# A change to a kernel

A Trainium2 kernel in raw Bass. Each change is traced through the code before it is run; then its result is given, and at the end why.

## The inputs

The reference program's inputs, by name, type and shape:

~~~text
x: float32 [128, 64, 1024]
itok_B_8_3872: int32 [128]
L0_cond_log_dt: float32 [64]
L0_cond_C: float32 [64, 64, 2]
L0_cond_log_A_real: float32 [64, 64]
L0_cond_A_imag: float32 [64, 64]
L0_cond_D: float32 [64]
L0_ffn_route_w: float32 [8, 1024]
L0_ffn_A: float32 [8, 16, 1024]
L0_ffn_Bw: float32 [8, 1024, 16]
~~~

## The kernel

This version passes the check below.

~~~python
import concourse.bass as bass
import numpy as np
from concourse import mybir
from contextlib import ExitStack
F32 = mybir.dt.float32
F32R = mybir.dt.float32r
I32 = mybir.dt.int32
ALU = mybir.AluOpType
ACT = mybir.ActivationFunctionType
AX = mybir.AxisListType
P = 128
ROUND = 12582912.0
TURN = 6.283185
def conv_ffn_kernel(nc, x, lens, log_dt, Cw, log_A_real, A_imag, D, route_w, Aw, Bw, out):
    B, H, L = x.shape
    N = A_imag.shape[1]
    E, R, _ = Aw.shape
    ER = E * R
    NB = L // P
    NE = NB // 2
    Q = 2 * P
    NS = NE - 1
    NW = ER + E
    HALF = L // 2
    G16 = 16
    assert B == P and 2 * N == P and ER == P and HALF == 512 and H % 8 == 0
    ctx = ExitStack()
    with ctx:
        def sb(name, shape, dt=F32):
            return ctx.enter_context(nc.sbuf_tensor(name, shape, dt))
        def bank(name):
            return ctx.enter_context(nc.psum_tensor(name, [P, 512], F32))
        def sem(name):
            return ctx.enter_context(nc.semaphore(name))
        ident = sb("ident", [P, P])
        twin = sb("twin", [P, P])
        egrid = sb("egrid", [P, Q])
        grid16 = sb("grid16", [P, G16])
        desc = sb("desc", [P, E])
        quarter = sb("quarter", [P, 1])
        posn = sb("posn", [P, NB])
        lens_i = sb("lens_i", [P, P], I32)
        lens_f = sb("lens_f", [P, P])
        mask = sb("mask", [P, 2, NE, P])
        zeros = sb("zeros", [1, P])
        Dcol = sb("Dcol", [P, H])
        route_nat = sb("route_nat", [E, L])
        A_nat = sb("A_nat", [P, L])
        B_nat = sb("B_nat", [P, NB, ER])
        Wt = sb("Wt", [P, NB, NW])
        Bw_hi = sb("Bw_hi", [P, L], F32R)
        Bw_lo = sb("Bw_lo", [P, L], F32R)
        logs = sb("logs", [H, N + 1])
        A_im = sb("A_im", [H, N])
        C_nat = sb("C_nat", [H, N, 2])
        V, VH, VL, RHO = range(4)
        LR, M0, M1, BR, CK = range(5)
        pack1 = sb("pack1", [H, 4, 2, N])
        pack2 = sb("pack2", [H, 5, 2, N])
        tab1 = sb("tab1", [P, 4, H])
        tab2 = sb("tab2", [P, 5, H])
        RHO_PARTS = [(0, H // 8), (H // 8, 3 * H // 8), (H // 2, H // 2)]
        rho16 = sb("rho16", [P, H, G16])
        magP = sb("magP", [P, H, G16])
        magQ = sb("magQ", [P, H, G16])
        ex = sb("ex", [H, 5, 2 * N])
        exps = sb("exps", [H, N + 1])
        w = sb("w", [H, N])
        w12 = sb("w12", [H, N], F32R)
        w2 = sb("w2", [H, N])
        v12 = sb("v12", [H, N], F32R)
        em1 = sb("em1", [H, N])
        sq = sb("sq", [H, 2, N])
        den = sb("den", [H, N])
        rden = sb("rden", [H, N])
        err = sb("err", [H, N])
        turns_of = sb("turns_of", [H, 2, N])
        Lm1 = sb("Lm1", [H, 2, N])
        Lre = sb("Lre", [H, N])
        prod = sb("prod", [H, 2, 2, N])
        cprod = sb("cprod", [H, 2, 2, N])
        Craw = sb("Craw", [H, 2, N])
        CA = sb("CA", [H, 2, N])
        warm = sb("warm", [P, 1])
        phase = sb("phase", [H, 2, N])
        rr = sb("rr", [H, 2 * N])
        er = sb("er", [H, 2 * N])
        sine = sb("sine", [H, 2, N])
        sine_half = sb("sine_half", [H, 2, N])
        cm1 = sb("cm1", [H, 2, N])
        xt = [sb(f"xt{s}", [P, L]) for s in range(4)]
        Xhi = [sb(f"Xhi{s}", [P, 2, HALF], F32R) for s in range(2)]
        Xlo = [sb(f"Xlo{s}", [P, 2, HALF], F32R) for s in range(2)]
        xeven = sb("xeven", [P, HALF])
        turns_h = [sb(f"turns_h{s}", [P, Q]) for s in range(2)]
        turns_t = [sb(f"turns_t{s}", [P, Q]) for s in range(2)]
        whole = [sb(f"whole{s}", [P, Q]) for s in range(2)]
        frac1 = [sb(f"frac1_{s}", [P, Q]) for s in range(2)]
        frac2 = sb("frac2", [P, Q])
        fraction = [sb(f"fraction{s}", [P, Q]) for s in range(2)]
        wave = [sb(f"wave_{s}", [P, Q]) for s in range(2)]
        wave1 = sb("wave1", [P, Q])
        Grev = [sb(f"Grev{s}", [P, Q]) for s in range(2)]
        Ghi = [sb(f"Ghi{s}", [P, Q], F32R) for s in range(4)]
        Glo = [sb(f"Glo{s}", [P, Q], F32R) for s in range(4)]
        Mx = [sb(f"Mx{s}", [P, P + 1]) for s in range(2)]
        kcol = [sb(f"kcol{s}", [P, 2]) for s in range(2)]
        krow = [sb(f"krow{s}", [2, P]) for s in range(2)]
        Bhi = [sb(f"Bhi{s}", [P, 2, P], F32R) for s in range(2)]
        Blo = [sb(f"Blo{s}", [P, 2, P], F32R) for s in range(2)]
        Traw = [sb(f"Traw{s}", [P, Q]) for s in range(2)]
        Thi = [sb(f"Thi{s}", [P, 2, P], F32R) for s in range(2)]
        Tlo = [sb(f"Tlo{s}", [P, 2, P], F32R) for s in range(2)]
        Sf = [sb(f"Sf{s}", [P, NS * P]) for s in range(2)]
        brought = sb("brought", [P, P])
        Shi = [sb(f"Shi{s}", [P, NS * P], F32R) for s in range(2)]
        Slo = [sb(f"Slo{s}", [P, NS * P], F32R) for s in range(2)]
        Y = sb("Y", [P, 2, NE, P])
        top = sb("top", [P, 1])
        rank = sb("rank", [P, E])
        best = sb("best", [P, 1])
        gate = sb("gate", [P, E])
        wh = sb("wh", [P, ER])
        whi = [sb(f"whi{s}", [P, P], F32R) for s in range(2)]
        wlo = [sb(f"wlo{s}", [P, P], F32R) for s in range(2)]
        ost = [sb(f"ost{s}", [P, L]) for s in range(2)]
        kdram = nc.dram_tensor("kdram", [2, P + Q], F32, kind="Internal").ap()
        psX = [bank("psXe"), bank("psXo")]
        psY = [bank("psYe"), bank("psYo")]
        psS = bank("psS")
        psZ = bank("psZ")
        psO = [bank("psO0"), bank("psO1")]
        psB = psO[0][:, :].rearrange("p (j w) -> p j w", j=2)[:, :, 0:P + 1]
        psWh = psZ[:, 256:256 + P]
        def psK(h):
            return psX[h.n][0:2, 0:P] if h.n < 2 else psZ[0:2, 384:384 + P]
        in_logs = sem("in_logs")
        in_par = sem("in_par")
        in_len = sem("in_len")
        in_D = sem("in_D")
        in_rw = sem("in_rw")
        in_A = sem("in_A")
        in_B = sem("in_B")
        pad_done = sem("pad_done")
        consts = sem("consts")
        cols_set = sem("cols_set")
        zero_row = sem("zero_row")
        v_set = sem("v_set")
        phases_done = sem("phases_done")
        sines_done = sem("sines_done")
        pack1_done = sem("pack1_done")
        pack2_done = sem("pack2_done")
        exps_set = sem("exps_set")
        den_set = sem("den_set")
        rden_set = sem("rden_set")
        ca_set = sem("ca_set")
        g_set = sem("g_set")
        tabs_turned = sem("tabs_turned")
        tab_done = sem("tab_done")
        rho_done = sem("rho_done")
        mag_done = sem("mag_done")
        mask_done = sem("mask_done")
        w_turned = sem("w_turned")
        w_done = sem("w_done")
        b_turned = sem("b_turned")
        bhi_set = sem("bhi_set")
        blo_set = sem("blo_set")
        x_in = [sem(f"x_in{s}") for s in range(4)]
        k_out = [sem(f"k_out{s}") for s in range(2)]
        t_in = [sem(f"t_in{s}") for s in range(2)]
        o_out = [sem(f"o_out{s}") for s in range(2)]
        turns_done = sem("turns_done")
        whole_done = sem("whole_done")
        frac1_done = sem("frac1_done")
        frac2_done = sem("frac2_done")
        frac_done = sem("frac_done")
        wave_done = sem("wave_done")
        wave1_done = sem("wave1_done")
        grev_done = sem("grev_done")
        ghi_done = sem("ghi_done")
        glo_done = sem("glo_done")
        mx_done = sem("mx_done")
        b_mm = sem("b_mm")
        kcol_done = sem("kcol_done")
        k_turned = sem("k_turned")
        krow_done = sem("krow_done")
        bhi_done = sem("bhi_done")
        blo_done = sem("blo_done")
        thi_done = sem("thi_done")
        tlo_done = sem("tlo_done")
        xt_done = sem("xt_done")
        xhi_done = sem("xhi_done")
        xeven_done = sem("xeven_done")
        xlo_even = sem("xlo_even")
        xlo_odd = sem("xlo_odd")
        s_mm = sem("s_mm")
        s0_copied = sem("s0_copied")
        brought_done = sem("brought_done")
        s_carried = sem("s_carried")
        shi_done = sem("shi_done")
        slo_done = sem("slo_done")
        y_mm = sem("y_mm")
        y_masked = sem("y_masked")
        z_mm = sem("z_mm")
        top_done = sem("top_done")
        rank_done = sem("rank_done")
        best_done = sem("best_done")
        gate_done = sem("gate_done")
        wh_done = sem("wh_done")
        wh_turned = sem("wh_turned")
        whi_done = sem("whi_done")
        wlo_done = sem("wlo_done")
        up_mm = sem("up_mm")
        added = sem("added")
        block = ctx.enter_context(nc.Block())
        class Head:
            def __init__(self, n):
                self.n = n
                self.half = n // 2
                self.quarter = n // 4
                self.s2 = n % 2
                self.s4 = n % 4
                self.there = 0 <= n < H
        def is_head(h, *numbers):
            return h.n in numbers
        def exponents(eng, start, n):
            heads = slice(start, start + n)
            eng.tensor_tensor(rho16[:, heads, :],
                              tab1[:, RHO, heads].rearrange("p (h a) -> p h a", a=1).to_broadcast([P, n, G16]),
                              grid16[:, :].rearrange("p (a g) -> p a g", a=1).to_broadcast([P, n, G16]),
                              ALU.mult).then_inc(rho_done, 1)
        def need(eng, s, count):
            if count > 0:
                eng.wait_ge(s, count)
        def run_steps(step):
            for i in range(H + 1):
                step(lambda d, i=i: Head(i + d))
        def col(t, h):
            return t[:, h.n:h.n + 1]
        def eo(t, j):
            return t[:, j, :]
        @block.sync
        def _(sp):
            sp.dma_start(logs[:, 0:N], log_A_real).then_inc(in_logs, 16)
            sp.dma_start(A_im[:, :], A_imag).then_inc(in_par, 16)
            sp.dma_start(C_nat[:, :, :], Cw).then_inc(in_par, 16)
            def head_rows(t, h):
                return bass.AP(t.tensor, h.n * L, [[H * L, P], [1, L]])
            def load_x(h):
                need(sp, added, (h.n - 3) * 2)
                sp.dma_start(xt[h.s4][:, :], head_rows(x, h)).then_inc(x_in[h.s4], 16)
            def write_kernel(h):
                need(sp, krow_done, h.n + 1)
                need(sp, t_in[h.s2], h.half * 16)
                sp.dma_start(bass.AP(kdram.tensor, h.s2 * (P + Q), [[P, 2], [1, P]]),
                             krow[h.s2][:, :]).then_inc(k_out[h.s2], 16)
            def skew_kernel(h):
                need(sp, thi_done, h.n - 1)
                need(sp, tlo_done, h.n - 1)
                need(sp, k_out[h.s2], h.half * 16 + 16)
                sp.dma_start(Traw[h.s2][:, :],
                             bass.AP(kdram.tensor, h.s2 * (P + Q), [[1, P], [1, Q]])
                             ).then_inc(t_in[h.s2], 16)
            def store_half(h, j):
                need(sp, added, h.n * 2 + j + 1)
                half = slice(j * 512, (j + 1) * 512)
                sp.dma_start(bass.AP(out.tensor, h.n * L + j * 512, [[H * L, P], [1, 512]]),
                             ost[h.s2][:, half]).then_inc(o_out[h.s2], 16)
            def step(head):
                if head(2).there:
                    load_x(head(2))
                    write_kernel(head(2))
                    skew_kernel(head(2))
            load_x(Head(0))
            sp.dma_start(A_nat[:, :], Aw.rearrange("e r d -> (e r) d")).then_inc(in_A, 16)
            sp.dma_start(route_nat[:, :], route_w).then_inc(in_rw, 16)
            sp.wait_ge(zero_row, 2)
            sp.dma_start(Dcol[P - 1:P, :], D.rearrange("(a h) -> a h", a=1)).then_inc(in_D, 16)
            for s in range(2):
                sp.dma_start(kdram[s:s + 1, Q:Q + P], zeros[:, :]).then_inc(pad_done, 16)
            with nc.allow_non_contiguous_dma(reason="expert rows of 16"):
                for e in range(E):
                    sp.dma_start(B_nat[:, :, e * R:(e + 1) * R],
                                 Bw[e].rearrange("(j p) r -> p j r", p=P)).then_inc(in_B, 16)
            sp.dma_start(lens_i[:, :], lens.partition_broadcast(P)).then_inc(in_len, 16)
            load_x(Head(1))
            sp.wait_ge(pad_done, 32)
            for n in range(2):
                write_kernel(Head(n))
                skew_kernel(Head(n))
            run_steps(step)
            for j in range(2):
                store_half(Head(H - 1), j)
            for s in range(2):
                sp.wait_ge(o_out[s], 16 * (H // 2 + s))
                sp.wait_ge(k_out[s], 16 * (H // 2))
                sp.wait_ge(t_in[s], 16 * (H // 2))
        @block.gpsimd
        def _(pool):
            pool.memset(zeros[:, :], 0.0).then_inc(zero_row, 1)
            pool.memset(Dcol[:, :], 0.0).then_inc(zero_row, 1)
            pool.memset(ident[:, :], 0.0).then_inc(consts, 1)
            pool.memset(twin[:, :], 0.0).then_inc(consts, 1)
            pool.iota(egrid[:, :], pattern=[[-1, Q]], base=Q - 1, channel_multiplier=0,
                      allow_small_or_imprecise_dtypes=True).then_inc(consts, 1)
            pool.iota(grid16[:, :], pattern=[[-1, G16]], base=G16 - 1, channel_multiplier=0,
                      allow_small_or_imprecise_dtypes=True).then_inc(consts, 1)
            pool.iota(desc[:, :], pattern=[[-1, E]], base=E, channel_multiplier=0,
                      allow_small_or_imprecise_dtypes=True).then_inc(consts, 1)
            pool.iota(posn[:, :], pattern=[[P, NB]], base=0, channel_multiplier=1,
                      allow_small_or_imprecise_dtypes=True).then_inc(consts, 1)
            pool.wait_ge(consts, 6)
            pool.affine_select(out=ident[:, :], in_=ident[:, :], compare_op=ALU.not_equal, fill=1.0,
                               base=0, pattern=[[-1, P]], channel_multiplier=1).then_inc(consts, 1)
            pool.affine_select(out=twin[:, :], in_=twin[:, :], compare_op=ALU.not_equal, fill=1.0,
                               base=N, pattern=[[-1, P]], channel_multiplier=1).then_inc(consts, 1)
            pool.wait_ge(consts, 8)
            pool.affine_select(out=twin[:, :], in_=twin[:, :], compare_op=ALU.not_equal, fill=1.0,
                               base=-N, pattern=[[-1, P]], channel_multiplier=1).then_inc(consts, 1)
            pool.wait_ge(consts, 9)
            pool.affine_select(out=twin[:, :], in_=twin[:, :], compare_op=ALU.not_equal, fill=1.0,
                               base=0, pattern=[[-1, P]], channel_multiplier=1).then_inc(consts, 1)
            ar, Ai = exps[:, 0:N], A_im[:, :]
            C_parts = C_nat[:, :, :].rearrange("h n c -> h c n")
            def over(t):
                return t.rearrange("h (a n) -> h a n", a=1).to_broadcast([H, 2, N])
            pool.wait_ge(in_par, 32)
            pool.tensor_tensor(sq[:, 1, :], Ai, Ai, ALU.mult).then_inc(g_set, 1)
            pool.tensor_tensor(cprod[:, 1, :, :], C_parts, over(Ai), ALU.mult).then_inc(g_set, 1)
            pool.wait_ge(exps_set, 1)
            pool.tensor_tensor(sq[:, 0, :], ar, ar, ALU.mult).then_inc(g_set, 1)
            pool.wait_ge(g_set, 3)
            pool.tensor_tensor(den[:, :], sq[:, 0, :], sq[:, 1, :], ALU.add).then_inc(den_set, 1)
            pool.tensor_tensor(cprod[:, 0, :, :], C_parts, over(ar), ALU.mult).then_inc(g_set, 1)
            pool.wait_ge(g_set, 4)
            pool.tensor_tensor(Craw[:, 0, :], cprod[:, 0, 0, :], cprod[:, 1, 1, :], ALU.subtract).then_inc(g_set, 1)
            pool.tensor_tensor(Craw[:, 1, :], cprod[:, 0, 1, :], cprod[:, 1, 0, :], ALU.add).then_inc(g_set, 1)
            pool.wait_ge(g_set, 6)
            pool.wait_ge(tab_done, 1)
            exponents(pool, *RHO_PARTS[1])
            pool.wait_ge(rden_set, 2)
            pool.tensor_tensor(CA[:, :, :], Craw[:, :, :], over(rden[:, :]), ALU.mult).then_inc(ca_set, 1)
            exponents(pool, *RHO_PARTS[2])
            def turn_parts(h):
                need(pool, whole_done, h.n + 1)
                need(pool, frac2_done, h.n - 1)
                pool.tensor_tensor(frac1[h.s2][:, :], whole[h.s2][:, :], turns_h[h.s2][:, :],
                                   ALU.subtract).then_inc(frac1_done, 1)
            def g_table(h):
                need(pool, wave_done, h.n + 1)
                need(pool, grev_done, h.n)
                pool.tensor_tensor(
                    wave1[:, :].rearrange("p (a b) -> p a b", b=G16),
                    wave[h.s2][:, :].rearrange("p (a b) -> p a b", b=G16),
                    magP[:, h.n:h.n + 1, :].rearrange("p a (b c) -> p (a b) c", c=1)
                    .to_broadcast([P, G16, G16]), ALU.mult).then_inc(wave1_done, 1)
                need(pool, wave1_done, h.n + 1)
                need(pool, b_mm, h.n - 1)
                need(pool, ghi_done, h.n - 1)
                need(pool, glo_done, h.n - 1)
                pool.tensor_tensor(
                    Grev[h.s2][:, :].rearrange("p (a b) -> p a b", b=G16),
                    wave1[:, :].rearrange("p (a b) -> p a b", b=G16),
                    magQ[:, h.n:h.n + 1, :].to_broadcast([P, G16, G16]),
                    ALU.mult).then_inc(grev_done, 1)
            def g_lo(h):
                need(pool, ghi_done, h.n + 1)
                need(pool, y_mm, (h.n - 3) * 2)
                pool.tensor_tensor(Glo[h.s4][:, :], Grev[h.s2][:, ::-1], Ghi[h.s4][:, :].bitcast(F32),
                                   ALU.subtract).then_inc(glo_done, 1)
            def t_lo(h):
                need(pool, thi_done, h.n + 1)
                need(pool, y_mm, (h.n - 1) * 2)
                pool.tensor_tensor(Tlo[h.s2][:, :, :].rearrange("p a b -> p (a b)"), Traw[h.s2][:, ::-1],
                                   Thi[h.s2][:, :, :].rearrange("p a b -> p (a b)").bitcast(F32),
                                   ALU.subtract).then_inc(tlo_done, 1)
            def x_lo(h):
                need(pool, xeven_done, h.n + 1)
                need(pool, y_mm, (h.n - 1) * 2)
                pool.tensor_tensor(Xlo[h.s2][:, 0, :], xeven[:, :], Xhi[h.s2][:, 0, :].bitcast(F32),
                                   ALU.subtract).then_inc(xlo_even, 1)
            def s_lo(h):
                need(pool, shi_done, h.n + 1)
                need(pool, y_mm, (h.n - 1) * 2)
                pool.tensor_tensor(Slo[h.s2][:, :], Sf[h.s2][:, :], Shi[h.s2][:, :].bitcast(F32),
                                   ALU.subtract).then_inc(slo_done, 1)
            def step(head):
                if head(0).there and not is_head(head(0), 0):
                    s_lo(head(0))
                if head(1).there:
                    x_lo(head(1))
                if head(3).there:
                    g_table(head(3))
                if head(1).there:
                    t_lo(head(1))
                if head(3).there:
                    g_lo(head(3))
                if head(4).there:
                    turn_parts(head(4))
            first = [Head(n) for n in range(4)]
            turn_parts(first[0])
            x_lo(first[0])
            pool.wait_ge(mag_done, 2)
            g_table(first[0])
            turn_parts(first[1])
            g_table(first[1])
            g_lo(first[0])
            turn_parts(first[2])
            g_lo(first[1])
            t_lo(first[0])
            g_table(first[2])
            s_lo(first[0])
            turn_parts(first[3])
            g_lo(first[2])
            run_steps(step)
        @block.scalar
        def _(act):
            with nc.allow_non_contiguous_dma(reason="64 numbers"):
                act.dma_start(logs[:, N:N + 1], log_dt.rearrange("(h a) -> h a", a=1)).then_inc(in_logs, 16)
            act.wait_ge(cols_set, 2)
            act.activation(warm[:, :], quarter[:, :], ACT.Sin)
            def turns(h):
                need(act, frac1_done, h.n - 1)
                need(act, whole_done, h.n - 1)
                act.activation(turns_h[h.s2][:, :], egrid[:, :], ACT.Identity,
                               scale=col(tab1[:, VH, :], h), bias=quarter[:, :]).then_inc(turns_done, 1)
                act.activation(turns_t[h.s2][:, :], egrid[:, :], ACT.Identity,
                               scale=col(tab1[:, V, :], h), bias=quarter[:, :]).then_inc(turns_done, 1)
            def sines(h):
                need(act, frac_done, h.n + 1)
                need(act, wave1_done, h.n - 1)
                act.activation(wave[h.s2][:, :], fraction[h.s2][:, :], ACT.Sin, scale=TURN).then_inc(wave_done, 1)
            def g_hi(h):
                need(act, grev_done, h.n + 1)
                need(act, y_mm, (h.n - 3) * 2)
                act.activation(Ghi[h.s4][:, :], Grev[h.s2][:, ::-1], ACT.Copy).then_inc(ghi_done, 1)
            def m_matrix(h):
                need(act, b_mm, h.n - 1)
                for j, table in enumerate((M0, M1)):
                    act.activation(Mx[h.s2][:, j * N:(j + 1) * N], twin[:, j * N:(j + 1) * N], ACT.Copy,
                                   scale=col(tab2[:, table, :], h)).then_inc(mx_done, 1)
                act.activation(Mx[h.s2][:, P:P + 1], col(tab2[:, CK, :], h), ACT.Copy).then_inc(mx_done, 1)
            def b_hi(h):
                need(act, b_mm, h.n + 1)
                need(act, k_turned, h.n - 1)
                act.activation(kcol[h.s2][:, 0:1], psB[:, 0, P:P + 1], ACT.Copy).then_inc(kcol_done, 1)
                act.activation(kcol[h.s2][:, 1:2], psB[:, 1, P:P + 1], ACT.Identity,
                               bias=Dcol[:, h.n:h.n + 1]).then_inc(kcol_done, 1)
                need(act, s_mm, h.n - 1)
                act.activation(Bhi[h.s2][:, :, :], psB[:, :, 0:P], ACT.Copy).then_inc(bhi_done, 1)
            def k_row(h):
                need(act, k_turned, h.n + 1)
                need(act, wh_turned, h.n - 2)
                need(act, k_out[h.s2], h.half * 16)
                act.activation(krow[h.s2][:, :], psK(h), ACT.Copy).then_inc(krow_done, 1)
            def t_hi(h):
                need(act, t_in[h.s2], h.half * 16 + 16)
                need(act, y_mm, (h.n - 1) * 2)
                act.activation(Thi[h.s2][:, :, :].rearrange("p a b -> p (a b)"), Traw[h.s2][:, ::-1],
                               ACT.Copy).then_inc(thi_done, 1)
            def x_hi(h, j):
                need(act, xt_done, h.n * 2 + j + 1)
                need(act, y_mm, (h.n - 1) * 2)
                act.activation(eo(Xhi[h.s2], j), psX[j][:, :], ACT.Copy).then_inc(xhi_done, 1)
            def x_even(h):
                need(act, xlo_even, h.n)
                act.activation(xeven[:, :], psX[0][:, :], ACT.Copy).then_inc(xeven_done, 1)
            def store(h):
                need(act, added, h.n * 2 + 2)
                act.dma_start(bass.AP(out.tensor, h.n * L, [[H * L, P], [1, L]]),
                              ost[h.s2][:, :]).then_inc(o_out[h.s2], 16)
            def first_state(h):
                need(act, s_mm, h.n + 1)
                need(act, shi_done, h.n - 1)
                need(act, slo_done, h.n - 1)
                act.activation(Sf[h.s2][:, 0:P], psS[:, 0:P], ACT.Copy).then_inc(s0_copied, 1)
            def s_hi(h):
                need(act, s_carried, h.n * 2 + 2)
                need(act, y_mm, (h.n - 1) * 2)
                act.activation(Shi[h.s2][:, :], Sf[h.s2][:, :], ACT.Copy).then_inc(shi_done, 1)
            def w_hi(h):
                need(act, wh_turned, h.n + 1)
                need(act, up_mm, (h.n - 1) * 2)
                act.activation(whi[h.s2][:, :], psWh, ACT.Copy).then_inc(whi_done, 1)
            def step(head):
                if head(0).there and not is_head(head(0), 0):
                    first_state(head(0))
                if head(4).there:
                    turns(head(4))
                if head(3).there:
                    m_matrix(head(3))
                if head(-2).there:
                    store(head(-2))
                if head(1).there and not is_head(head(0), 0):
                    x_hi(head(1), 0)
                    x_hi(head(1), 1)
                if head(0).there and not is_head(head(0), 0):
                    s_hi(head(0))
                if head(1).there and not is_head(head(0), 0):
                    x_even(head(1))
                if head(2).there:
                    b_hi(head(2))
                if head(3).there:
                    sines(head(3))
                if head(2).there:
                    k_row(head(2))
                if head(1).there:
                    t_hi(head(1))
                if head(-1).there:
                    w_hi(head(-1))
                if head(3).there:
                    g_hi(head(3))
            first = [Head(n) for n in range(4)]
            x_hi(first[0], 0)
            x_hi(first[0], 1)
            x_even(first[0])
            act.wait_ge(tabs_turned, 1)
            act.activation(tab1[:, :, :], psY[0][:, 0:4 * H].rearrange("p (t h) -> p t h", h=H),
                           ACT.Copy).then_inc(tab_done, 1)
            act.wait_ge(phases_done, 1)
            act.activation(sine[:, :, :], phase[:, :, :], ACT.Sin, scale=TURN).then_inc(sines_done, 1)
            act.activation(sine_half[:, :, :], phase[:, :, :], ACT.Sin, scale=TURN / 2).then_inc(sines_done, 1)
            act.wait_ge(consts, 10)
            act.wait_ge(tab_done, 1)
            turns(first[0])
            act.wait_ge(rho_done, 3)
            act.activation(magP[:, :, :], rho16[:, :, :], ACT.Exp, scale=float(G16)).then_inc(mag_done, 1)
            act.activation(magQ[:, :, :], rho16[:, :, :], ACT.Exp).then_inc(mag_done, 1)
            sines(first[0])
            act.wait_ge(tabs_turned, 2)
            act.activation(tab2[:, :, :], psY[1][:, 0:5 * H].rearrange("p (t h) -> p t h", h=H),
                           ACT.Copy).then_inc(tab_done, 1)
            act.wait_ge(tab_done, 2)
            m_matrix(first[0])
            turns(first[1])
            m_matrix(first[1])
            act.wait_ge(in_D, 16)
            b_hi(first[0])
            k_row(first[0])
            sines(first[1])
            turns(first[2])
            g_hi(first[0])
            b_hi(first[1])
            k_row(first[1])
            g_hi(first[1])
            for j in range(2):
                act.wait_ge(b_turned, j + 1)
                act.activation(Bw_hi[:, j * 512:(j + 1) * 512], psY[j][:, :],
                               ACT.Copy).then_inc(bhi_set, 1)
            t_hi(first[0])
            first_state(first[0])
            sines(first[2])
            m_matrix(first[2])
            x_hi(first[1], 0)
            x_hi(first[1], 1)
            x_even(first[1])
            turns(first[3])
            s_hi(first[0])
            g_hi(first[2])
            run_steps(step)
        @block.vector
        def _(dve):
            count = [0]
            def link(ins, but=0):
                count[0] += 1
                ins.then_inc(v_set, 1)
                dve.wait_ge(v_set, count[0] - but)
            TS, TT, STT = dve.tensor_scalar, dve.tensor_tensor, dve.scalar_tensor_tensor
            LOG2E, LN2_HI, LN2_LO = 1.4426950408889634, 0.693359375, -2.12194440e-4
            TAYLOR = (1 / 720, 1 / 120, 1 / 24, 1 / 6, 0.5, 1.0)
            def horner(p, r, c):
                return STT(p, p, c, r, ALU.add, ALU.mult)
            v, k, r, p, t = (ex[:, j, 0:N + 1] for j in range(5))
            dve.memset(quarter[0:N, :], -0.25).then_inc(cols_set, 1)
            dve.memset(quarter[N:P, :], 0.0).then_inc(cols_set, 1)
            dve.wait_ge(in_logs, 32)
            link(TS(v, logs[:, :], 88.0, -87.0, ALU.min, ALU.max))
            link(TS(k, v, LOG2E, ROUND, ALU.mult, ALU.add))
            link(TS(k, k, ROUND, None, ALU.subtract))
            link(STT(r, k, -LN2_HI, v, ALU.mult, ALU.add))
            link(STT(r, k, -LN2_LO, r, ALU.mult, ALU.add))
            link(TS(p, r, 1.0 / 5040, None, ALU.mult))
            link(horner(p, r, TAYLOR[0]))
            link(horner(p, r, TAYLOR[1]), 1)
            link(TS(t.bitcast(I32), k, 127.0, None, ALU.add), 1)
            link(horner(p, r, TAYLOR[2]), 1)
            link(TS(t.bitcast(I32), t.bitcast(I32), 23, None, ALU.logical_shift_left), 1)
            for c in TAYLOR[3:]:
                link(horner(p, r, c))
            STT(exps[:, :], p, 1.0, t, ALU.add, ALU.mult).then_inc(exps_set, 1)
            dve.wait_ge(exps_set, 1)
            dve.wait_ge(in_par, 32)
            ar, dt, Ai = exps[:, 0:N], exps[:, N:N + 1], A_im[:, :]
            link(TS(rr[:, 0:N], ar, dt, -1.0, ALU.mult, ALU.mult), 1)
            link(TS(w[:, :], Ai, dt, None, ALU.mult))
            v, k, r, p, t = (ex[:, j, :] for j in range(5))
            inv = 1.0 / (2.0 * np.pi)
            c1 = float(np.round(inv * 2**14) / 2**14)
            c2 = float(np.round((inv - c1) * 2**27) / 2**27)
            c3 = float(inv - c1 - c2)
            V0, VH0, VL0, rho = (pack1[:, j, 0, :] for j in (V, VH, VL, RHO))
            w1, v1 = w12[:, :].bitcast(F32), v12[:, :].bitcast(F32)
            scales = (1.0, float(Q))
            link(TS(rr[:, N:2 * N], rr[:, 0:N], float(Q), None, ALU.mult), 1)
            link(TS(V0, w[:, :], inv, None, ALU.mult), 1)
            link(TS(v, rr[:, :], 88.0, -87.0, ALU.min, ALU.max), 1)
            link(dve.tensor_copy(w12[:, :], w[:, :]), 1)
            link(TS(k, v, LOG2E, ROUND, ALU.mult, ALU.add), 1)
            link(TT(w2[:, :], w[:, :], w1, ALU.subtract), 1)
            link(TS(k, k, ROUND, None, ALU.subtract), 1)
            link(TS(err[:, :], w1, c1, None, ALU.mult), 1)
            link(STT(r, k, -LN2_HI, v, ALU.mult, ALU.add), 1)
            link(dve.tensor_copy(v12[:, :], V0), 1)
            link(STT(r, k, -LN2_LO, r, ALU.mult, ALU.add), 1)
            link(TT(err[:, :], v1, err[:, :], ALU.subtract), 1)
            link(TS(p, r, 1.0 / 5040, None, ALU.mult), 1)
            link(STT(err[:, :], w1, -c2, err[:, :], ALU.mult, ALU.add), 1)
            link(horner(p, r, TAYLOR[0]), 1)
            link(STT(err[:, :], w2[:, :], -c1, err[:, :], ALU.mult, ALU.add), 1)
            link(horner(p, r, TAYLOR[1]), 1)
            link(STT(err[:, :], w2[:, :], -c2, err[:, :], ALU.mult, ALU.add), 1)
            link(horner(p, r, TAYLOR[2]), 1)
            link(STT(VL0, w1, -c3, err[:, :], ALU.mult, ALU.add), 1)
            link(dve.tensor_copy(VH0, v1), 1)
            link(dve.tensor_copy(rho, rr[:, 0:N]), 1)
            link(horner(p, r, TAYLOR[3]))
            dve.tensor_copy(pack1[:, :, 1, :], pack1[:, :, 0, :]).then_inc(pack1_done, 1)
            for j, e in enumerate(scales):
                link(TS(turns_of[:, j, :], V0, e, ROUND, ALU.mult, ALU.add), 1)
            link(horner(p, r, TAYLOR[4]), 1)
            link(TS(turns_of[:, :, :], turns_of[:, :, :], ROUND, None, ALU.subtract), 1)
            link(horner(p, r, TAYLOR[5]), 1)
            for j, e in enumerate(scales):
                link(STT(phase[:, j, :], VH0, e, turns_of[:, j, :], ALU.mult, ALU.subtract), 1)
            link(TS(t.bitcast(I32), k, 127.0, None, ALU.add), 1)
            for j, e in enumerate(scales):
                link(STT(phase[:, j, :], VL0, -e, phase[:, j, :], ALU.mult, ALU.add), 1)
            link(TS(t.bitcast(I32), t.bitcast(I32), 23, None, ALU.logical_shift_left), 1)
            TS(phase[:, :, :], phase[:, :, :], 0.5, -0.5, ALU.min, ALU.max).then_inc(phases_done, 1)
            dve.wait_ge(v_set, count[0])
            link(STT(er[:, :], p, 1.0, t, ALU.add, ALU.mult), 1)
            e1, e256 = er[:, 0:N], er[:, N:2 * N]
            dve.wait_ge(den_set, 1)
            dve.reciprocal(rden[:, :], den[:, :]).then_inc(rden_set, 1)
            dve.wait_ge(rden_set, 1)
            TS(rden[:, :], rden[:, :], -2.0, None, ALU.mult).then_inc(rden_set, 1)
            dve.wait_ge(consts, 10)
            dve.wait_ge(tab_done, 1)
            exponents(dve, *RHO_PARTS[0])
            def over(t):
                return t.rearrange("h (a n) -> h a n", a=1).to_broadcast([H, 2, N])
            def whole_turns(h):
                need(dve, turns_done, h.n * 2 + 2)
                need(dve, frac1_done, h.n - 1)
                dve.tensor_scalar(whole[h.s2][:, :], turns_t[h.s2][:, :], ROUND, ROUND,
                                  ALU.add, ALU.subtract).then_inc(whole_done, 1)
            def fractions(h):
                need(dve, frac1_done, h.n + 1)
                need(dve, frac_done, h.n)
                dve.scalar_tensor_tensor(frac2[:, :], egrid[:, :], col(tab1[:, VL, :], h), frac1[h.s2][:, :],
                                         ALU.mult, ALU.add).then_inc(frac2_done, 1)
            def clamp(h):
                need(dve, frac2_done, h.n + 1)
                need(dve, wave_done, h.n - 1)
                dve.tensor_scalar(fraction[h.s2][:, :], frac2[:, :], -0.5, 0.5,
                                  ALU.max, ALU.min).then_inc(frac_done, 1)
            def x_lo(h):
                need(dve, xhi_done, h.n * 2 + 2)
                need(dve, y_mm, (h.n - 1) * 2)
                dve.tensor_tensor(eo(Xlo[h.s2], 1), psX[1][:, :], eo(Xhi[h.s2], 1).bitcast(F32),
                                  ALU.subtract).then_inc(xlo_odd, 1)
            def largest(h):
                need(dve, z_mm, h.n + 1)
                need(dve, gate_done, h.n)
                dve.reduce_max(top[:, :], psZ[:, 0:E], axis=AX.X).then_inc(top_done, 1)
            def first_largest(h):
                need(dve, top_done, h.n + 1)
                dve.scalar_tensor_tensor(rank[:, :], psZ[:, 0:E], top[:, :], desc[:, :],
                                         ALU.is_equal, ALU.mult).then_inc(rank_done, 1)
            def first_best(h):
                need(dve, rank_done, h.n + 1)
                dve.reduce_max(best[:, :], rank[:, :], axis=AX.X).then_inc(best_done, 1)
            def gates(h):
                need(dve, best_done, h.n + 1)
                need(dve, wh_done, h.n)
                dve.tensor_scalar(gate[:, :], rank[:, :], best[:, :], top[:, :],
                                  ALU.is_equal, ALU.mult).then_inc(gate_done, 1)
            def gated(h):
                need(dve, gate_done, h.n + 1)
                need(dve, wh_turned, h.n)
                dve.tensor_tensor(wh[:, :].rearrange("p (e r) -> p e r", r=R),
                                  psZ[:, E:NW].rearrange("p (e r) -> p e r", r=R),
                                  gate[:, :].rearrange("p (e a) -> p e a", a=1)
                                  .to_broadcast([P, E, R]), ALU.mult).then_inc(wh_done, 1)
            def carry(h):
                need(dve, s0_copied, h.n + 1)
                for j in range(NS - 1):
                    need(dve, s_carried, h.n * 2 + j)
                    old, new = slice(j * P, (j + 1) * P), slice((j + 1) * P, (j + 2) * P)
                    for to, fr in ((slice(0, N), slice(N, P)), (slice(N, P), slice(0, N))):
                        dve.scalar_tensor_tensor(brought[to, :], Sf[h.s2][fr, old],
                                                 tab2[fr, BR, h.n:h.n + 1], psS[to, new],
                                                 ALU.mult, ALU.add).then_inc(brought_done, 1)
                    need(dve, brought_done, h.n * 4 + j * 2 + 2)
                    dve.scalar_tensor_tensor(Sf[h.s2][:, new], Sf[h.s2][:, old], col(tab2[:, LR, :], h),
                                             brought[:, :], ALU.mult, ALU.add).then_inc(s_carried, 1)
            def b_lo(h):
                need(dve, bhi_done, h.n + 1)
                need(dve, s_mm, h.n - 1)
                dve.tensor_tensor(Blo[h.s2][:, :, :], psB[:, :, 0:P], Bhi[h.s2][:, :, :].bitcast(F32),
                                  ALU.subtract).then_inc(blo_done, 1)
            def w_lo(h):
                need(dve, whi_done, h.n + 1)
                need(dve, up_mm, (h.n - 1) * 2)
                dve.tensor_tensor(wlo[h.s2][:, :], psWh, whi[h.s2][:, :].bitcast(F32),
                                  ALU.subtract).then_inc(wlo_done, 1)
            def cut(h, j):
                need(dve, y_mm, h.n * 2 + j + 1)
                need(dve, z_mm, h.n)
                dve.tensor_tensor(Y[:, j, :, :].rearrange("p a b -> p (a b)"), psY[j][:, :],
                                  mask[:, j, :, :].rearrange("p a b -> p (a b)"),
                                  ALU.mult).then_inc(y_masked, 1)
            def add(h, j):
                need(dve, up_mm, h.n * 2 + j + 1)
                need(dve, x_in[h.s4], h.quarter * 16 + 16)
                need(dve, o_out[h.s2], h.half * 16)
                half = slice(j * 512, (j + 1) * 512)
                dve.tensor_tensor(ost[h.s2][:, half], psO[j][:, :], xt[h.s4][:, half],
                                  ALU.add).then_inc(added, 1)
            def step(head):
                if head(0).there:
                    carry(head(0))
                if is_head(head(0), 0):
                    whole_turns(head(3))
                    x_lo(head(1))
                if head(-1).there:
                    largest(head(-1))
                if head(3).there:
                    fractions(head(3))
                if head(-1).there:
                    first_largest(head(-1))
                if head(3).there:
                    clamp(head(3))
                if head(-1).there:
                    first_best(head(-1))
                    gates(head(-1))
                    gated(head(-1))
                if head(1).there and not is_head(head(0), 0):
                    x_lo(head(1))
                if head(2).there:
                    b_lo(head(2))
                if head(-1).there:
                    w_lo(head(-1))
                if head(4).there:
                    whole_turns(head(4))
                if head(0).there:
                    cut(head(0), 0)
                    cut(head(0), 1)
                if head(-1).there:
                    add(head(-1), 0)
                    add(head(-1), 1)
            first = [Head(n) for n in range(4)]
            dve.wait_ge(v_set, count[0])
            dve.wait_ge(sines_done, 2)
            link(TT(Lm1[:, 1, :], e1, sine[:, 0, :], ALU.mult), 1)
            link(STT(cm1[:, :, :], sine_half[:, :, :], -2.0, sine_half[:, :, :], ALU.mult, ALU.mult), 1)
            link(TT(pack2[:, BR, 0, :], sine[:, 1, :], e256, ALU.mult), 1)
            link(TT(em1[:, :], e1, cm1[:, 0, :], ALU.mult), 1)
            link(STT(pack2[:, LR, 0, :], cm1[:, 1, :], 1.0, e256, ALU.add, ALU.mult), 1)
            link(STT(Lm1[:, 0, :], e1, -1.0, em1[:, :], ALU.add, ALU.add), 1)
            whole_turns(first[0])
            dve.wait_ge(ca_set, 1)
            link(TT(prod[:, 1, :, :], CA[:, :, :], over(Lm1[:, 1, :]), ALU.mult), 1)
            link(TS(Lre[:, :], Lm1[:, 0, :], 1.0, None, ALU.add), 1)
            link(TT(prod[:, 0, :, :], CA[:, :, :], over(Lm1[:, 0, :]), ALU.mult))
            link(TT(pack2[:, CK, 0, :], prod[:, 0, 0, :], prod[:, 1, 1, :], ALU.subtract), 1)
            link(TT(pack2[:, CK, 1, :], prod[:, 0, 1, :], prod[:, 1, 0, :], ALU.add))
            link(dve.tensor_copy(pack2[:, LR, 1, :], pack2[:, LR, 0, :]), 1)
            link(TS(pack2[:, BR, 1, :], pack2[:, BR, 0, :], -1.0, None, ALU.mult), 1)
            fractions(first[0])
            link(TT(prod[:, 0, :, :], pack2[:, CK, :, :], over(Lre[:, :]), ALU.mult), 1)
            link(TT(prod[:, 1, :, :], pack2[:, CK, :, :], over(Lm1[:, 1, :]), ALU.mult))
            clamp(first[0])
            link(TT(pack2[:, M0, 0, :], prod[:, 0, 0, :], prod[:, 1, 1, :], ALU.subtract), 1)
            link(TT(pack2[:, M1, 0, :], prod[:, 0, 1, :], prod[:, 1, 0, :], ALU.add))
            dve.tensor_copy(pack2[:, M0, 1, :], pack2[:, M1, 0, :]).then_inc(pack2_done, 1)
            TS(pack2[:, M1, 1, :], pack2[:, M0, 0, :], -1.0, None, ALU.mult).then_inc(pack2_done, 1)
            whole_turns(first[1])
            x_lo(first[0])
            fractions(first[1])
            clamp(first[1])
            dve.wait_ge(w_turned, 1)
            dve.tensor_copy(Wt[:, 0:4, E:NW], psZ[:, :].rearrange("p (c w) -> p c w", w=P)).then_inc(w_done, 1)
            dve.tensor_copy(Wt[:, 4:8, E:NW], psO[1][:, :].rearrange("p (c w) -> p c w", w=P)).then_inc(w_done, 1)
            dve.tensor_copy(Wt[:, :, 0:E], psS[:, 0:NB * E].rearrange("p (c w) -> p c w", w=E)).then_inc(w_done, 1)
            b_lo(first[0])
            whole_turns(first[2])
            dve.wait_ge(in_len, 16)
            link(dve.tensor_copy(lens_f[:, :], lens_i[:, :]))
            for c in range(NB):
                TS(mask[:, c % 2, c // 2, :], lens_f[:, :], posn[:, c:c + 1], None,
                   ALU.is_gt).then_inc(mask_done, 1)
            b_lo(first[1])
            fractions(first[2])
            clamp(first[2])
            for j in range(2):
                dve.wait_ge(bhi_set, j + 1)
                TT(Bw_lo[:, j * 512:(j + 1) * 512], psY[j][:, :],
                   Bw_hi[:, j * 512:(j + 1) * 512].bitcast(F32), ALU.subtract).then_inc(blo_set, 1)
            dve.wait_ge(mask_done, NB)
            dve.wait_ge(tab_done, 2)
            run_steps(step)
        @block.tensor
        def _(pe):
            def three(dst, pairs, first, last):
                n = 3 * len(pairs)
                i = 0
                for (ah, al), (bh, bl) in pairs:
                    for a, b in ((ah, bh), (ah, bl), (al, bh)):
                        mm = pe.matmul(dst, a, b, start=first and i == 0, stop=last and i == n - 1,
                                       skip_group_check=True)
                        i += 1
                return mm
            def turn_x(h, j):
                need(pe, x_in[h.s4], h.quarter * 16 + 16)
                need(pe, *((xlo_odd, h.n) if j else (xeven_done, h.n)))
                if is_head(h, 1):
                    pe.wait_ge(krow_done, j + 1)
                for c in range(NE):
                    at = (2 * c + j) * P
                    last = pe.transpose(psX[j][:, c * P:(c + 1) * P], xt[h.s4][:, at:at + P], ident[:, :])
                last.then_inc(xt_done, 1)
            def project(h, j):
                need(pe, y_masked, h.n * 2 + j + 1)
                if j == 0:
                    need(pe, wlo_done, h.n)
                    need(pe, krow_done, min(h.n + 3, H))
                for c in range(NE):
                    last = pe.matmul(psZ[:, 0:NW], Y[:, j, c, :], Wt[:, 2 * c + j, :],
                                     start=(j == 0 and c == 0), stop=(j == 1 and c == NE - 1),
                                     skip_group_check=True)
                if j == 1:
                    last.then_inc(z_mm, 1)
            def bring(h):
                need(pe, xhi_done, h.n * 2 + 2)
                need(pe, xlo_even, h.n + 1)
                need(pe, xlo_odd, h.n + 1)
                need(pe, bhi_done, h.n + 1)
                need(pe, blo_done, h.n + 1)
                need(pe, s_carried, h.n * 2)
                w = NS * P
                three(psS[:, 0:w],
                      [((Bhi[h.s2][:, j, :], Blo[h.s2][:, j, :]), (Xhi[h.s2][:, j, 0:w], Xlo[h.s2][:, j, 0:w]))
                       for j in range(2)], True, True).then_inc(s_mm, 1)
            def inputs(h):
                need(pe, added, (h.n - 3) * 2 - 1)
                need(pe, blo_done, h.n)
                need(pe, mx_done, h.n * 3 + 3)
                need(pe, grev_done, h.n + 1)
                for j in range(2):
                    last = pe.matmul(psB[:, j, :], Grev[h.s2][:, j * P:(j + 1) * P],
                                     Mx[h.s2][:, :], start=True, stop=True, skip_group_check=True)
                last.then_inc(b_mm, 1)
            def turn_k(h):
                need(pe, kcol_done, h.n * 2 + 2)
                need(pe, krow_done, h.n)
                if h.n < 2:
                    need(pe, *((xlo_odd, 1) if h.n else (xeven_done, 1)))
                need(pe, wh_done, h.n - 2)
                need(pe, wlo_done, h.n - 3)
                pe.transpose(psK(h), kcol[h.s2][:, :], ident[:, :]).then_inc(k_turned, 1)
            def within(h, j):
                need(pe, thi_done, h.n + 1)
                need(pe, tlo_done, h.n + 1)
                T = [(Thi[h.s2][:, j, :], Tlo[h.s2][:, j, :]) for j in range(2)]
                X = [(Xhi[h.s2][:, j, :], Xlo[h.s2][:, j, :]) for j in range(2)]
                if is_head(h, 0):
                    pe.wait_ge(blo_set, j + 1)
                need(pe, y_masked, h.n * 2 - 1 + j)
                three(psY[j][:, :], [(T[0], X[j])] + [(T[1], X[0])] * j, True, False)
            def from_states(h):
                need(pe, shi_done, h.n + 1)
                need(pe, slo_done, h.n + 1)
                need(pe, glo_done, h.n + 1)
                for j in range(2):
                    G = tuple(g[h.s4][:, j * P:(j + 1) * P] for g in (Ghi, Glo))
                    three(psY[j][:, P:512], [(G, (Shi[h.s2][:, :], Slo[h.s2][:, :]))],
                          False, True).then_inc(y_mm, 1)
            def turn_wh(h):
                need(pe, wh_done, h.n + 1)
                need(pe, wlo_done, h.n)
                pe.transpose(psWh, wh[:, :], ident[:, :]).then_inc(wh_turned, 1)
            def up(h, ahead):
                need(pe, whi_done, h.n + 1)
                need(pe, wlo_done, h.n + 1)
                if ahead.there:
                    need(pe, blo_done, ahead.n + 1)
                for j in range(2):
                    need(pe, added, h.n * 2 - 1 + j)
                    half = slice(j * 512, (j + 1) * 512)
                    three(psO[j][:, :], [((whi[h.s2][:, :], wlo[h.s2][:, :]),
                                          (Bw_hi[:, half], Bw_lo[:, half]))],
                          True, True).then_inc(up_mm, 1)
            def step(head):
                if head(0).there:
                    bring(head(0))
                if head(-1).there:
                    project(head(-1), 0)
                    project(head(-1), 1)
                if head(1).there:
                    turn_x(head(1), 0)
                    turn_x(head(1), 1)
                if head(2).there and not is_head(head(0), 0):
                    inputs(head(2))
                if head(0).there:
                    within(head(0), 0)
                    within(head(0), 1)
                if is_head(head(0), 0):
                    inputs(head(2))
                if head(2).there:
                    turn_k(head(2))
                if head(-1).there:
                    turn_wh(head(-1))
                if head(0).there:
                    from_states(head(0))
                if head(-1).there:
                    up(head(-1), head(2))
            def turn_tables(pack, bank_, n):
                for t in range(n):
                    last = pe.transpose(bank_[:, t * H:(t + 1) * H],
                                        pack[:, t, :, :].rearrange("h a n -> h (a n)"), ident[0:H, 0:H])
                last.then_inc(tabs_turned, 1)
            first = [Head(n) for n in range(2)]
            pe.wait_ge(consts, 10)
            turn_x(first[0], 0)
            turn_x(first[0], 1)
            pe.wait_ge(pack1_done, 1)
            turn_tables(pack1, psY[0], 4)
            pe.wait_ge(in_A, 16)
            pe.wait_ge(in_rw, 16)
            for c in range(NB):
                cols = slice((c % 4) * P, (c % 4 + 1) * P)
                pe.transpose((psO[1] if c // 4 else psZ)[:, cols], A_nat[:, c * P:(c + 1) * P], ident[:, :])
            for c in range(NB):
                last = pe.transpose(psS[:, c * E:(c + 1) * E], route_nat[:, c * P:(c + 1) * P],
                                    ident[0:E, 0:E])
            last.then_inc(w_turned, 1)
            pe.wait_ge(pack2_done, 2)
            turn_tables(pack2, psY[1], 5)
            inputs(first[0])
            turn_k(first[0])
            pe.wait_ge(in_B, 16 * E)
            for c in range(NB):
                cols = slice((c % 4) * P, (c % 4 + 1) * P)
                if c % 4 == 0:
                    pe.wait_ge(tab_done, c // 4 + 1)
                last = pe.transpose(psY[c // 4][:, cols], B_nat[:, c, :], ident[:, :])
                if c % 4 == 3:
                    last.then_inc(b_turned, 1)
            inputs(first[1])
            turn_k(first[1])
            pe.wait_ge(w_done, 3)
            run_steps(step)
_INS = ['x', 'itok_B_8_3872', 'L0_cond_log_dt', 'L0_cond_C', 'L0_cond_log_A_real', 'L0_cond_A_imag',
        'L0_cond_D', 'L0_ffn_route_w', 'L0_ffn_A', 'L0_ffn_Bw']
def kernel(**inputs):
    import numpy as _np
    import concourse.bacc as _bacc
    from concourse import mybir as _mybir
    from concourse.bass_utils import run_bass_kernel_spmd as _run
    nc = _bacc.Bacc("TRN2", target_bir_lowering=False, num_devices=1)
    arrays, args = {}, []
    for name in _INS:
        a = _np.ascontiguousarray(inputs[name])
        arrays[f"in_{name}_dram"] = a
        args.append(nc.dram_tensor(f"in_{name}_dram", a.shape, _mybir.dt.from_np(a.dtype), kind="ExternalInput").ap())
    shape = inputs['x'].shape
    args.append(nc.dram_tensor("out_0_dram", shape, _mybir.dt.float32, kind="ExternalOutput").ap())
    conv_ffn_kernel(nc, *args)
    r = _run(nc, [arrays], core_ids=[0])
    return r.results[0]["out_0_dram"]
~~~

## The check

Each version is built for the chip and then run in the instruction-level simulator with its race detector on. The run must end, and the outputs must be finite and agree with the reference within bounds. A version can fail by a data race, a semaphore race, a deadlock, NaN or inf, wrong values, a read of memory that it has not written, or a refusal by the build. The simulator fills memory that was never written with NaN and refuses most reads of bytes that still belong to an earlier tile. The race detector takes semaphore waits and drains, with what follows from them, as order. Queue order serves between TensorE's matmuls and transposes, except in the row-tile case below; on another engine it does not order a compute instruction's write after an earlier compute instruction's read, whatever the distance. It also counts as data races, when nothing orders them, two engines on one PSUM bank and 32-partition quadrant, reads included; two matmuls from different row tiles of one tiling mode into one bank and quadrant; and two Pool instructions in which different Q7 cores both read or both write the same 16 partitions, the cores being counted from each operand's start partition. A wait on an engine's compute instruction covers its earlier compute instructions. Most reads of SBUF or PSUM bytes last written under another tensor's name are refused, padding included.

## Change 1, to the kernel above

~~~diff
--- before.py
+++ after.py
@@ -124,6 +124,8 @@
         whi = [sb(f"whi{s}", [P, P], F32R) for s in range(2)]
         wlo = [sb(f"wlo{s}", [P, P], F32R) for s in range(2)]
         ost = [sb(f"ost{s}", [P, L]) for s in range(2)]
+        xint = nc.dram_tensor("xint", [P, H, L], F32, kind="Internal").ap()
+        identr = sb("identr",[P,P],F32R)
         kdram = nc.dram_tensor("kdram", [2, P + Q], F32, kind="Internal").ap()
         psX = [bank("psXe"), bank("psXo")]
         psY = [bank("psYe"), bank("psYo")]
@@ -248,7 +250,7 @@
                 return bass.AP(t.tensor, h.n * L, [[H * L, P], [1, L]])
             def load_x(h):
                 need(sp, added, (h.n - 3) * 2)
-                sp.dma_start(xt[h.s4][:, :], head_rows(x, h)).then_inc(x_in[h.s4], 16)
+                sp.dma_start(xt[h.s4][:, :], head_rows(xint, h)).then_inc(x_in[h.s4], 16)
             def write_kernel(h):
                 need(sp, krow_done, h.n + 1)
                 need(sp, t_in[h.s2], h.half * 16)
@@ -271,6 +273,7 @@
                     load_x(head(2))
                     write_kernel(head(2))
                     skew_kernel(head(2))
+            sp.dma_start(xint, x).then_inc(in_A,16)
             load_x(Head(0))
             sp.dma_start(A_nat[:, :], Aw.rearrange("e r d -> (e r) d")).then_inc(in_A, 16)
             sp.dma_start(route_nat[:, :], route_w).then_inc(in_rw, 16)
@@ -318,6 +321,7 @@
             pool.affine_select(out=twin[:, :], in_=twin[:, :], compare_op=ALU.not_equal, fill=1.0,
                                base=-N, pattern=[[-1, P]], channel_multiplier=1).then_inc(consts, 1)
             pool.wait_ge(consts, 9)
+            pool.tensor_tensor(identr[:,:],ident[:,:],ident[:,:],ALU.mult)
             pool.affine_select(out=twin[:, :], in_=twin[:, :], compare_op=ALU.not_equal, fill=1.0,
                                base=0, pattern=[[-1, P]], channel_multiplier=1).then_inc(consts, 1)
             ar, Ai = exps[:, 0:N], A_im[:, :]
@@ -828,7 +832,7 @@
                     pe.wait_ge(krow_done, j + 1)
                 for c in range(NE):
                     at = (2 * c + j) * P
-                    last = pe.transpose(psX[j][:, c * P:(c + 1) * P], xt[h.s4][:, at:at + P], ident[:, :])
+                    last = pe.transpose(psX[j][:, c * P:(c + 1) * P].bitcast(F32R), xt[h.s4][:, at:at + P].bitcast(F32R), identr[:, :])
                 last.then_inc(xt_done, 1)
             def project(h, j):
                 need(pe, y_masked, h.n * 2 + j + 1)
~~~

### Trace

1. The hunks, in order.
- Hunk 1 adds the internal DRAM tensor `xint` [P, H, L] F32 and the SBUF tensor `identr` [128,128] F32R, 512 bytes a partition.
- Hunk 2 makes `load_x` read `head_rows(xint, h)` in place of `x`; `xt[h.s4]` and `x_in[h.s4]` stay.
- Hunk 3 adds `sp.dma_start(xint, x).then_inc(in_A,16)` just before `load_x(Head(0))`; it touches `xint` and `in_A`.
- Hunk 4 adds a Pool `tensor_tensor` that writes `identr` from `ident`, with no increment.
- Hunk 5 makes `turn_x` transpose F32R views of `xt` into F32R views of `psX[j]`, with `identr`.

2. The build comes first, so each new operand is checked.
- The copy `xint <- x` is DRAM to DRAM, F32 on both sides, so no cast is asked of the SP queue. The Trainium skill, "DMA: Bandwidth & Descriptors", reports DRAM to DRAM transfers completing on SP.
- Descriptors: even one per row of L = 1024 floats gives 128·H rows over 16 engines, 8·H each. H is at most 128, as `logs` is [H, N+1], so at most 1024, far below 65,535.
- The Pool op has all operands in SBUF, starting at partition 0. It writes F32R from F32 inputs, the form `Glo` already takes from Pool.
- The transpose output is a 4-byte view of PSUM in the input's dtype, 128 columns inside one bank.
- `xt` is written as F32 by a DMA and now read by TensorE as F32R. Whether the builder demands a rounding producer for an F32R operand, the Trainium skill does not say. A refusal remains possible, but no printed line shows one.

3. Who writes `xint` before its first read? Only the new DMA, which increments `in_A` by 16 on completion. The next SP line is `load_x(Head(0))`: `need(sp, added, (0 - 3) * 2)` has count -6, so `need` emits nothing. The DMA `xt[0] <- head_rows(xint, 0)` is therefore issued directly after the copy. It reads offset 0 with pattern [[H·L, 128], [1, L]], that is `xint[:, 0, :]`, bytes that the copy writes.

4. Does the shared queue order the two DMAs? The same skill page states that two DMAs through one engine or queue are not ordered. By that page, a DMA reading what an earlier one wrote is to be issued after a wait on the earlier one's semaphore. The SP block contains no wait on `in_A`; the only one is `pe.wait_ge(in_A, 16)` on TensorE. The write of `xint` and the read by head 0's load are unordered on every schedule. If the load ran before the copy landed, it would read unwritten bytes; the underlying fault is still the unordered pair.

5. The later loads. `load_x(Head(1))` has count -4, so no wait. The earlier `sp.wait_ge(zero_row, 2)` covers two Pool memsets only, so this read is unordered too. Heads 2 and 3 have counts -2 and 0, and follow waits on `krow_done`, `k_out` and `t_in`. These chain back through TensorE's `in_A` wait. Head 10 waits `added >= 14` and head H-1 waits `added >= 2(H-4)`; both depend on that same wait.

6. `in_A` now receives two increments of 16: the `xint` copy and the `A_nat` load, total 32. `pe.wait_ge(in_A, 16)` is unchanged. The copy alone, the `A_nat` load alone, or parts of both can meet it. The transposes of `A_nat[:, c * P:(c + 1) * P]` are then not known to follow their load. This is a data race. TensorE reaches it only after `turn_x(first[0], 0)`, which waits `x_in[0] >= 16`, and after `pack1_done`, hence after the load of step 3.

7. `identr` on Pool. Its input `ident` is finished by the seventh `consts` increment, and `pool.wait_ge(consts, 9)` precedes the read. TensorE first reads `identr` after `pe.wait_ge(consts, 10)`. The tenth increment sits on the `affine_select` of `twin` that follows the new op. By the check's rule a wait on a compute instruction covers the engine's earlier compute instructions, so this read is ordered. The neighbouring select touches `twin` only and shares no bytes with the new op. Values: 1·1 and 0·0 reproduce the identity.

8. Hunk 5 at run time. The `psX` columns and waits are those of before: for j = 1, c = 3, `at` = 896 and the output columns are 384 to 512. If the F32R pass rounds x, then `Xlo = psX - Xhi` is zero and the split's precision is lost. That would show only in the final comparison, after the earlier faults.

9. Ranking. A build refusal over the F32R view of `xt` would come first, but rests on no printed line. The unordered write and read of `xint` are the fourth and fifth DMAs that SP issues, and are certain on every schedule. The data race on `A_nat` is also certain but is met later, and wrong values later still. The forecast is a data race on `xint` at head 0's load.

Verdict before the run: it fails with a data race (chance of passing: 2 in 100).

### Result

The version failed with a data race.

~~~text
RaceCondition: Single-core race (core 0)
READ(xint) without proper synchronization with prior op WRITE(xint) that updates in_A to 16, but this READ only waited on in_A >= 0. Both are SDMA packets (numbered per (queue, engine) ring, over the whole run, in the order their producers registered them): prior is packets on HWDGE queue of SP (qSPDynamicHW) engines 0,1,2,3,4,5,6,7,8,9,10,11,12,13,14,15 (#3 on engine 0); current is packets on HWDGE queue of SP (qSPDynamicHW) engines 0,1,2,3,4,5,6,7,8,9,10,11,12,13,14,15 (#4 on engine 0): the two DMAs spray these bytes over their engines differently (or the simulator does not know which engine [cut]
Prior Instruction I-55 :  SP DMACopy out=[dt.float32@xint_set:[[16384, 512], [1, 16384]]] in=[dt.float32@in_x_dram_set:[[16384, 512], [1, 16384]]] queue=qSPDynamicHW mode=Copy oob_is_err=True cce_op=AluOpType.bypass single_packet=False ant_dge_precooked=False  update:S[in_A]+=16
Current Instruction I-56 :  SP DMACopy out=[dt.float32@xt0_set:[[1024, 128], [1, 1024]]] in=[dt.float32@xint_set:[[65536, 128], [1, 1024]]] queue=qSPDynamicHW mode=Copy oob_is_err=True cce_op=AluOpType.bypass single_packet=False ant_dge_precooked=True  update:S[x_in0]+=16
~~~

## Trying a fix

Steps 3 and 4 found this fault: I-55 writes `xint`, I-56 is head 0's load into `xt0`, with `in_A >= 0` meaning no wait. The repair is an SP wait on a separate count, which also gives `in_A` its single producer back. The message is cut.

~~~diff
--- before.py
+++ after.py
@@ -144,4 +144,5 @@
         in_A = sem("in_A")
         in_B = sem("in_B")
+        x_staged = sem("x_staged")
         pad_done = sem("pad_done")
         consts = sem("consts")
@@ -274,5 +275,6 @@
                     write_kernel(head(2))
                     skew_kernel(head(2))
-            sp.dma_start(xint, x).then_inc(in_A,16)
+            sp.dma_start(xint, x).then_inc(x_staged, 16)
+            sp.wait_ge(x_staged, 16)
             load_x(Head(0))
             sp.dma_start(A_nat[:, :], Aw.rearrange("e r d -> (e r) d")).then_inc(in_A, 16)
~~~

`x_staged` has one producer, and its full 16 precedes every `load_x` on SP, so all reads of `xint` are ordered. `in_A` again counts only the `A_nat` load. The wait depends on nothing but the copy, so no cycle arises, and one semaphore is added. `identr` is covered by `consts >= 10`. The build has passed the F32R operands. What remains is whether their transpose keeps all bits of x; a rounding could give wrong values. Chance of passing: 82 in 100.

The patched version passed the check.

The pass confirms that the wait on `x_staged` orders the copy before every load from `xint`, and that the outputs stay within bounds; the patched version was not run on a chip. It cures the fault and keeps the staging and the `identr` transposes. It gives up the overlap of the copy with the SP loads behind it, such as `A_nat`. The run does not test the separate count alone, nor prove the F32R transpose exact.

## Why change 1 failed

The deciding rule is from the Trainium skill, "DMA: Bandwidth & Descriptors": the issuing engine has to wait for the writer's full completion count before it issues the reading DMA. Before the change, the wait-free `load_x(Head(0))` was safe because it read the input `x`, which nothing writes.

On a chip. A chip would be harmed too: the load can fetch stale `xint` bytes (not run).

The trace in hindsight. Steps 3 and 4 decided it. Some details of steps 5 and 6 are false, and they do not bear on the verdict. In step 5, no wait on `t_in` precedes head 2's load: the count `h.half * 16` is 0 for heads 0 and 1, so the first such wait is in head 2's `write_kernel`, ahead of head 3's load.

In step 6, the `A_nat` load alone cannot meet the wait: the copy is issued earlier over the same 16 DMA engines, and an engine's semaphore increment lands only after that engine's earlier writes. Nor do parts of both meet it: TensorE gets there only after `x_in[0] >= 16`, and head 0's load runs behind the copy on the same 16 engines, so on a chip the copy's 16 is there already. The wait still does not prove that `A_nat` has landed.

The row step 65536 in I-56 gives H = 64. The doubt of step 2 is settled for this build, which accepted the F32R views of `xt` and `psX`. The data race of step 6 on `A_nat` was not reached by the first run, and the patched version no longer has two producers on `in_A`. The condition of step 8 stays open: the patched version keeps the F32R transpose and its outputs agree within bounds, which does not show whether the transpose rounds.

To carry over. When a change stages an input through an internal DRAM tensor, check that every DMA reading it is issued after the copy's full completion count, by a wait on the issuing engine or by a chain of waits that leads back to one, above all where the existing wait count is zero or negative for the first trips. Also recount every existing wait on a semaphore that the new DMA shares.
